# Vision block: patch embedding, state-space mixer, MLP and eight-expert mixture

A Trainium2 kernel in raw Bass, and a series of changes to it. Each change is traced through the code, then its result is given.

The kernel embeds 576 patch tokens, normalises them, runs a state-space mixer over six groups of up to three images, then an MLP and a mixture of eight experts. The Tensor engine forms every matrix product and transpose in eight PSUM banks, which are reused under several names such as `TILE_BANK`, `PROJ_RING`, `SEG`, `G` and `XT`. The Scalar engine evaluates the activation functions and takes many results out of PSUM, the Vector engine does elementwise work and statistics, and Pool does powers, masks and the low parts of some split weights. Each engine runs its own instruction queue. Counting semaphores order both the data and the reuse of each bank.

## The inputs

The reference program's inputs, by name, type and shape:

~~~text
x: float32 [16, 3, 96, 96]
L0_tok_conv_w: float32 [192, 3, 16, 16]
L0_tok_conv_b: float32 [192]
L0_tok_pos_table: float32 [1024, 192]
L0_attn_norm1_w: float32 [192]
L0_attn_in_proj_W: float32 [192, 1025]
L0_attn_conv_w: float32 [640, 4]
L0_attn_conv_b: float32 [640]
L0_attn_dt_bias: float32 [1]
L0_attn_A_log: float32 [1]
L0_attn_D: float32 [1]
L0_attn_ssm_norm_w: float32 [384]
L0_attn_out_proj_W: float32 [384, 192]
L0_attn_norm2_w: float32 [192]
L0_attn_mlp_W1: float32 [192, 768]
L0_attn_mlp_W2: float32 [768, 192]
L0_ffn_Wg: float32 [192, 8]
L0_ffn_W1: float32 [8, 192, 384]
L0_ffn_b1: float32 [8, 384]
L0_ffn_W2: float32 [8, 384, 192]
L0_ffn_b2: float32 [8, 192]
~~~

## The kernel

This version passes the check below. Parts that the changes do not touch are left out, as marked.

~~~python
from contextlib import ExitStack
import concourse.bass as bass
from concourse import mybir
ALU = mybir.AluOpType
ACT = mybir.ActivationFunctionType
F32 = mybir.dt.float32
F32R = mybir.dt.float32r
U32 = mybir.dt.uint32
P = 128
IMAGES, LENGTH = 16, 36
T = IMAGES * LENGTH
D = 192
REST = D - P
PATCH_CHUNKS = 768 // P
INNER = 384
IC = INNER // P
STATE = 128
TAPS = 4
PROJ = 2 * INNER + 2 * STATE + 1
FF = 768
FC = FF // P
EXPERTS = 8
HID = 384
HC = HID // P
EPS = 1e-5
TILES = [(k * P, min(P, T - k * P)) for k in range((T + P - 1) // P)]
NT = len(TILES)
HALF_TILES = [range(0, 2), range(2, NT)]
HALVES = [(0, 2 * P), (2 * P, T - 2 * P)]
PER = 3
GROUP = PER * LENGTH
GROUPS = [(g * GROUP, min(GROUP, T - g * GROUP)) for g in range((T + GROUP - 1) // GROUP)]
NG = len(GROUPS)
FULL = T // GROUP
LAST = T - FULL * GROUP
B_, C_, X0 = 0, 1, 2
CONV_SRC = [3, 4, 0, 1, 2]
PROJ_COL = [INNER + P * s for s in CONV_SRC] + [P * j for j in range(IC)]
NQ = len(CONV_SRC)
ITEMS = [(0, 0), (1, 0), (2, 0), (3, 0), (0, 1), (1, 1), (2, 1), (3, 1)] + \
    [(q, h) for q in range(4, NQ + IC) for h in range(2)]
V_CONVW = 0
V_CONVB = V_CONVW + NQ * TAPS
# ... lines 44 to 47 left out
V_SSM = V_N2C + 1
V_DTB = V_SSM + IC
V_ALOG = V_DTB + 1
V_D = V_ALOG + 1
V_WGA = V_D + 1
V_WGC = V_WGA + EXPERTS
V_ALL = V_WGC + EXPERTS
EXPERT_W1 = 2 * HID
EXPERT_W2 = HC * D
SPREAD = 32 + EXPERTS
def build(nc, patches, posbias, vectors, in_proj, out_proj, mlp1, mlp2, first, second, b2, out):
    with ExitStack() as ctx:
        def sb(name, shape, dt=F32):
            return ctx.enter_context(nc.sbuf_tensor(name, shape, dt))
        def sem(name):
            return ctx.enter_context(nc.semaphore(name))
        bank = [ctx.enter_context(nc.psum_tensor(f"bank{i}", [P, 512], F32)) for i in range(8)]
        TILE_BANK = bank[0:5]
        WORK = bank[5:8]
        TURN = [(bank[0][:, 0:256], bank[1][0:REST, 0:256]), (bank[2][:, 0:320], bank[3][0:REST, 0:320])]
        PROJ_RING = [bank[5], bank[6], bank[7], bank[1]]
        DT_ROW = [bank[4][0:1, 0:256], bank[0][0:1, 0:320]]
        DT_COL = bank[2]
        SUMS = [bank[5], bank[6]]
        SEG = [bank[4], bank[2]]
        G = [bank[3], bank[0]]
        LAST_ITEMS = [bank[4], bank[2]]
        XT = [bank[1], bank[3], bank[0], bank[7]]
        WEIGHT1 = [bank[5], bank[6]]
        GATE_T = [(0, 512, bank[3]), (512, T, bank[4])]
        def scan_pair(n, m, first_bank, second_bank):
            return first_bank[0:m, n * GROUP:n * GROUP + m] if n < 4 else \
                second_bank[0:m, (n - 4) * GROUP:(n - 4) * GROUP + m]
# ... lines 81 to 153 left out
        gate_rows = nc.dram_tensor("gate_rows", (EXPERTS, T), F32).ap()
# ... lines 155 to 210 left out
        MLP_UPS = 2 * FC
        UPS = 2 * HC
        LAG = 2
        PERIODS = EXPERTS - 2
        def w1_at(e):
            return 1 if isinstance(e, int) and e == 0 else e * 2
        def w2_at(e):
            return 2 * e + 2 if isinstance(e, int) and e == EXPERTS - 1 else e * 2 + 3
        POW_U, POW_X, POW_3, POW_4, POW_2 = 0, 2, (4, 6), (5, 7), 7
        def work(n):
            return WORK[n % len(WORK)]
        def item_bank(n):
            return PROJ_RING[n % 4] if n < len(ITEMS) - 2 else LAST_ITEMS[n - len(ITEMS) + 2]
        def covering(k):
            return -(-(TILES[k][0] + TILES[k][1]) // GROUP)
# ... lines 226 to 250 left out
            def gate_weights(e, landed):
                sp.dma_start(cb[:, e * T:(e + 1) * T], gate_rows[e:e + 1, :].broadcast_to([P, T]))\
                    .then_inc(landed, 16)
# ... lines 254 to 277 left out
        def _(pool):
            own = [0]
            def link(ins):
                own[0] += 1
                ins.then_inc(pool_own, 1)
                pool.wait_ge(pool_own, own[0])
            g = nc.gpsimd
            def power(t, a, b):
                g.tensor_tensor(t[:, a:b], t[:, a:b], minus_half[:, 0:b - a], ALU.pow).then_inc(power_done, 1)
            link(g.memset(ident[:, :], 0.0))
# ... lines 288 to 302 left out
            g.memset(b2s[:, :, :].bitcast(F32), 0.0).then_inc(b2_zeroed, 1)
            pool.wait_ge(ld_vec, 16)
            pool.wait_ge(consts, 6)
            g.tensor_scalar(skip[:, :], ident[0:GROUP, 0:GROUP], vec[0:GROUP, V_D:V_D + 1], 0.0, ALU.mult,
                            ALU.add).then_inc(skip_ready, 1)
            for n, tiles in enumerate(HALF_TILES):
                pool.wait_ge(base_ready, n + 1)
                power(ustd, tiles.start, tiles.stop)
            power(rstd, 0, NT)
            pool.wait_ge(power_done, POW_X + 1)
            pool.wait_ge(ld_b2, 32)
            pool.wait_ge(b2_zeroed, 1)
            for row in (0, 32):
                g.tensor_scalar(b2s[row:row + EXPERTS, 0, :], b2_sb[row:row + EXPERTS, :], 1.0, 0.0, ALU.mult,
                                ALU.add).then_inc(b2_hi, 1)
            pool.wait_ge(b2_hi, 2)
            g.tensor_tensor(b2s[0:EXPERTS, 1, :], b2_sb[0:EXPERTS, :], b2s[0:EXPERTS, 0, :].bitcast(F32),
                            ALU.subtract).then_inc(b2_ready, 1)
            pool.wait_ge(ld_m1, 16)
            for j, col in enumerate((V_N2A, V_N2C)):
                n2 = vec[:, col:col + 1]
                g.tensor_scalar(m1_h[:, j, :], w_m1[:, j, :], n2, 0.0, ALU.mult, ALU.add).then_inc(m1_hi, 1)
                pool.wait_ge(m1_hi, j + 1)
                link(g.tensor_scalar(w_m1[:, j, :], w_m1[:, j, :], n2, 0.0, ALU.mult, ALU.add))
                g.tensor_tensor(m1_l[:, j, :], w_m1[:, j, :], m1_h[:, j, :].bitcast(F32), ALU.subtract)\
                    .then_inc(m1_lo, 1)
            pool.wait_ge(da_in, 1)
            for n in range(4):
                g.tensor_scalar(da_after[:, n, :], after[:, :], da[:, n:n + 1], 0.0, ALU.mult, ALU.add)\
                    .then_inc(da_ready, 1)
            pool.wait_ge(exp_done, 3)
            g.tensor_tensor(decay[:, 0:FULL, :], decay[:, 0:FULL, :],
                            upto[:, :].rearrange("r (a c) -> r a c", a=1).broadcast_to([GROUP, FULL, GROUP]),
                            ALU.mult).then_inc(decay_done, 1)
            g.tensor_tensor(decay[0:LAST, FULL, 0:LAST], decay[0:LAST, FULL, 0:LAST], upto[0:LAST, 0:LAST],
                            ALU.mult).then_inc(decay_done, 1)
            for n, (t0, m) in enumerate(GROUPS):
                pool.wait_ge(mix_raw, n + 1)
                g.tensor_tensor(mix[0:m, n, 0:m], mix[0:m, n, 0:m], skip[0:m, 0:m], ALU.add)\
                    .then_inc(mix_done, 1)
            pool.wait_ge(ld_m2, 16)
            g.tensor_scalar(m2[:, :, 0, :], w_m2[:, :, :], 1.0, 0.0, ALU.mult, ALU.add).then_inc(m2_hi, 1)
            pool.wait_ge(m2_hi, 1)
            g.tensor_tensor(m2[:, :, 1, :], w_m2[:, :, :], m2[:, :, 0, :].bitcast(F32), ALU.subtract)\
                .then_inc(m2_lo, 1)
            def squares_added(n):
                t0, m = GROUPS[n]
                pool.wait_ge(yz_sq, n + 1)
                total = yz2[:, 0, t0:t0 + m]
                link(g.tensor_tensor(total, total, yz2[:, 1, t0:t0 + m], ALU.add))
                g.tensor_tensor(total, total, yz2[:, 2, t0:t0 + m], ALU.add).then_inc(yz_sum, 1)
            def mlp_factors(n):
                tiles = HALF_TILES[n]
                pool.wait_ge(ss4_done, tiles.stop)
                t = ss4[:, tiles.start:tiles.stop]
                link(g.tensor_scalar(t, t, 1.0 / D, EPS, ALU.mult, ALU.add))
                power(ss4, tiles.start, tiles.stop)
            for n in range(4):
                squares_added(n)
            pool.wait_ge(ss3_base, 1)
            power(ss3, 0, 2)
            squares_added(4)
            squares_added(5)
            mlp_factors(0)
            pool.wait_ge(ss3_most, 1)
            pool.wait_ge(ss3_base, 2)
            power(ss3, 2, NT)
            mlp_factors(1)
            def low1(s, count):
                pool.wait_ge(ex_hi, count)
                g.tensor_tensor(e1_l[s][:, :, :].rearrange("p a n -> p (a n)"), w_e1[s][:, 0:EXPERT_W1],
                                e1_h[s][:, :, :].rearrange("p a n -> p (a n)").bitcast(F32),
                                ALU.subtract).then_inc(ex_lo, 1)
            def low2(s, count):
                pool.wait_ge(ex_hi, count)
                g.tensor_tensor(e2[s][:, :, 1, :], w_e2[s][:, :, :], e2[s][:, :, 0, :].bitcast(F32),
                                ALU.subtract).then_inc(ex_lo, 1)
            low1(0, 1)
            low1(1, 2)
            low2(0, 3)
            for n, tiles in enumerate(HALF_TILES):
                pool.wait_ge(base_ready, 3 + n)
                power(rstd, tiles.start, tiles.stop)
            low1(0, w1_at(2))
            low2(1, w2_at(1))
            pool.wait_ge(zeroed, 1)
            pool.wait_ge(cwT_copy, 2)
            g.tensor_scalar(cs[0:EXPERTS, :], cwT, 1.0, 0.0, ALU.mult, ALU.add).then_inc(cwT_hi, 1)
            pool.wait_ge(cwT_hi, 1)
            g.tensor_tensor(cs[32:SPREAD, :], cwT, cs[0:EXPERTS, :].bitcast(F32), ALU.subtract)\
                .then_inc(cwT_lo, 1)
            pool.wait_ge(cwT_lo, 1)
            low1(1, w1_at(3))
            low2(0, w2_at(2))
# ... lines 397 to 402 left out
        def _(act):
            a = nc.scalar
            own = [0]
            def link(ins):
                own[0] += 1
                ins.then_inc(act_own, 1)
                act.wait_ge(act_own, own[0])
            a.preload_act_table_set("natural_log_exp_and_others")
            act.wait_ge(ld_vec, 16)
            a.activation(exp_a[:, :], vec[0:GROUP, V_ALOG:V_ALOG + 1], ACT.Exp).then_inc(a_ready, 1)
            act.wait_ge(ld_in, 16)
            for j, v in enumerate((V_N1A, V_N1C)):
                a.activation(in_h[:, j, :], w_in[:, j, :], ACT.Copy, scale=vec[:, v:v + 1]).then_inc(in_hi, 1)
            act.wait_ge(ld_out, 16)
            for c in range(IC):
                a.activation(out_h[:, c, :], w_out[:, c, :], ACT.Copy,
                             scale=vec[:, V_SSM + c:V_SSM + c + 1]).then_inc(out_hi, 1)
            def turn_high(n):
                t0, m = HALVES[n % 2]
                srcA, srcB = TURN[n % 2]
                act.wait_ge(turned, n + 1)
                a.copy(xa_h[:, t0:t0 + m], srcA).then_inc(turned_hi, 1)
                a.copy(xc[0:REST, t0:t0 + m], srcB).then_inc(turned_hi, 1)
            def take_item(n):
                q, h = ITEMS[n]
                t0, m = HALVES[h]
                src = item_bank(n)[:, 0:m]
                act.wait_ge(proj_done, n + 1)
                if q >= NQ:
                    a.activation(zs[:, q - NQ, t0:t0 + m], src, ACT.Silu).then_inc(proj_used, 1)
                    return
                w = V_CONVW + CONV_SRC[q] * TAPS + TAPS - 1
                b = V_CONVB + CONV_SRC[q]
                a.copy(xraw[:, q, t0:t0 + m], src)
                a.activation(conv[:, q, t0:t0 + m], src, ACT.Identity, scale=vec[:, w:w + 1],
                             bias=vec[:, b:b + 1]).then_inc(proj_used, 1)
            turn_high(0)
            take_item(0)
            take_item(1)
            turn_high(1)
            for n in range(2, 6):
                take_item(n)
            act.wait_ge(dtr_done, 1)
            for (t0, m), src in zip(HALVES, DT_ROW):
                a.copy(dt_row[:, t0:t0 + m], src).then_inc(dtr_read, 1)
            take_item(6)
            take_item(7)
            act.wait_ge(dt_in, 1)
            link(a.activation(dt_abs[:, :], dtv[:, :], ACT.Abs))
            link(a.activation(dt_exp[:, :], dt_abs[:, :], ACT.Exp, scale=-1.0))
            a.activation(dt_ln[:, :], dt_exp[:, :], ACT.Ln, bias=1.0).then_inc(dt_soft, 1)
            take_item(8)
            take_item(9)
            act.wait_ge(seg_done, 1)
            a.activation(decay[:, 0:4, :].rearrange("p g t -> p (g t)"), SEG[0][0:GROUP, 0:4 * GROUP],
                         ACT.Exp).then_inc(exp_done, 1)
            act.wait_ge(seg_done, 2)
            a.activation(decay[:, 4, :], SEG[1][0:GROUP, 0:GROUP], ACT.Exp).then_inc(exp_done, 1)
            a.activation(decay[0:LAST, FULL, 0:LAST], SEG[1][0:LAST, GROUP:GROUP + LAST], ACT.Exp)\
                .then_inc(exp_done, 1)
            a.preload_act_table_set("silu_and_others")
            def silu(q):
                act.wait_ge(conv_done, q + 1)
                a.activation(conv[:, q, :], conv[:, q, :], ACT.Silu).then_inc(silu_done, 1)
            silu(B_)
            silu(C_)
            silu(X0)
            silu(X0 + 1)
            take_item(10)
            take_item(11)
            silu(X0 + 2)
            take_item(12)
            take_item(13)
            for n in range(0, NG, 2):
                m = GROUPS[n][1]
                act.wait_ge(xt_done, n + 1)
                a.copy(xt[0:m, n, :], XT[n % 4][0:m, 0:INNER]).then_inc(xt_even, 1)
                if n < 4:
                    take_item(14 + n // 2)
            a.preload_act_table_set("gelu_and_others")
            for n, (t0, m) in enumerate(GROUPS):
                act.wait_ge(yz_done, n + 1)
                a.activation(yz2[:, :, t0:t0 + m], yz[:, :, t0:t0 + m], ACT.Square).then_inc(yz_sq, 1)
                a.copy(yz_h[:, :, t0:t0 + m], yz[:, :, t0:t0 + m]).then_inc(yz_hi, 1)
            for k, (t0, m) in enumerate(TILES):
                act.wait_ge(res_done, k + 1)
                if k:
                    act.wait_ge(ss4_done, k)
                a.activation(squares[0:m, :], res[0:m, k, :], ACT.Square, accum_out=ss4[0:m, k:k + 1])\
                    .then_inc(ss4_done, 1)
                if k == NT - 2:
                    turn_high(2)
            def gelu(bk, chunk, h, ups, bias):
                t0, m = HALVES[h]
                act.wait_ge(up_done, ups)
                a.activation(hid[:, chunk, t0:t0 + m], bk[:, 0:m], ACT.Gelu, bias=bias)\
                    .then_inc(up_used, 1)
            def high1(s, loads):
                act.wait_ge(ld_e1[s], loads)
                a.copy(e1_h[s][:, :, :].rearrange("p a n -> p (a n)"), w_e1[s][:, 0:EXPERT_W1])\
                    .then_inc(ex_hi, 1)
            def high2(s, loads):
                act.wait_ge(ld_e2[s], loads)
                a.copy(e2[s][:, :, 0, :], w_e2[s][:, :, :]).then_inc(ex_hi, 1)
            for n in range(MLP_UPS):
                gelu(work(n), n % FC, n // FC, n + 1, 0.0)
# ... lines 509 to 516 left out
            def expert_gelu(s, j, ups):
                h, c = divmod(j, HC)
                gelu(work(j), s * HC + c, h, ups, w_e1[s][:, EXPERT_W1 + c:EXPERT_W1 + c + 1])
            def expert_high(s, j, before):
                h, c = divmod(j, HC)
                t0, m = HALVES[h]
                if isinstance(before, int) and before == 0:
                    act.wait_ge(up_used, MLP_UPS + j + 1 if h == 0 else MLP_UPS + UPS + j - HC + 1)
                else:
                    act.wait_ge(scaled, before + (j + 1 - UPS))
                a.copy(hid_h[:, s * HC + c, t0:t0 + m], hid[:, s * HC + c, t0:t0 + m]).then_inc(hid_hi, 1)
            turn_high(4)
            for j in range(2 * HC):
# ... lines 530 to 532 left out
            expert_high(0, 0, 0)
            act.wait_ge(gate_done, 1)
            for (t0, m), bk in zip(HALVES, (bank[1], bank[4])):
                a.copy(scoreT[:, t0:t0 + m], bk[0:EXPERTS, 0:m]).then_inc(gate_read, 1)
            expert_high(0, 1, 0)
            expert_gelu(0, HC, MLP_UPS + UPS + 1)
            expert_high(0, 2, 0)
            expert_gelu(0, HC + 1, MLP_UPS + UPS + 2)
            act.wait_ge(gap_done, 1)
            a.activation(th[:, :], gap[:, :], ACT.Tanh, scale=0.5).then_inc(th_done, 1)
            expert_gelu(0, HC + 2, MLP_UPS + UPS + 3)
            for j in range(HC):
                expert_gelu(1, HC + j, MLP_UPS + UPS + HC + j + 1)
                expert_high(0, HC + j, 0)
            act.wait_ge(cwT_done, 1)
            for t0, t1, bk in GATE_T:
                a.copy(cwT[:, t0:t1], bk[0:EXPERTS, 0:t1 - t0]).then_inc(cwT_copy, 1)
            expert_high(1, 0, UPS)
            high1(0, 32)
# ... lines 552 to 556 left out
            def expert(s, before, loads1, loads2, lag=LAG):
                for j in range(UPS + lag):
                    if j < UPS:
                        expert_gelu(s, j, before + (MLP_UPS + j + 1))
                    if j >= lag:
                        expert_high(s, j - lag, before)
                    if j == 2 and loads1 is not None:
                        high1(1 - s, loads1)
                    if j == 4:
                        high2(s, loads2)
# ... lines 567 to 572 left out
        def _(dve):
            v = nc.vector
            own = [0]
            def step(ins):
                own[0] += 1
                ins.then_inc(dve_own, 1)
            def link(ins):
                step(ins)
                dve.wait_ge(dve_own, own[0])
# ... lines 582 to 585 left out
            link(v.tensor_copy(wg_h[:, :, :], wg))
            v.tensor_tensor(wg_l[:, :, :], wg, wg_h[:, :, :].bitcast(F32), ALU.subtract).then_inc(wg_ready, 1)
            for j, (w, r) in enumerate(((V_N1A, P), (V_N1C, REST))):
                dve.wait_ge(in_hi, j + 1)
                v.scalar_tensor_tensor(in_l[0:r, j, :], w_in[0:r, j, :], vec[0:r, w:w + 1],
                                       in_h[0:r, j, :].bitcast(F32), ALU.mult, ALU.subtract).then_inc(in_lo, 1)
            def add_bias(a, b):
                link(v.tensor_tensor(pos[:, a + 1:b + 1, :], pos[:, a + 1:b + 1, :],
                                     pos[:, 0:1, :].broadcast_to([P, b - a, D]), ALU.add))
            dve.wait_ge(ld_pos, 16)
            add_bias(0, 2)
            def embed(k):
                m = TILES[k][1]
                dve.wait_ge(tok_done, k + 1)
                v.tensor_tensor(h0[0:m, k, :], TILE_BANK[k][0:m, 0:D], pos[0:m, k + 1, :], ALU.add)\
                    .then_inc(h0_done, 1)
            def embed_stats(k, last):
                m = TILES[k][1]
                dve.wait_ge(h0_done, k + 1)
                link(v.bn_stats(stats[0:m, k, :], h0[0:m, k, :]))
                ins = v.bn_aggr(mv[0:m, k, :], stats[0:m, k, :])
                (link if last else step)(ins)
            def embed_base(tiles):
                a, b = tiles.start, tiles.stop
                v.tensor_scalar(ustd[:, a:b], mv[:, a:b, 1], 1.0 + EPS, EPS * EPS, ALU.mult, ALU.add)\
                    .then_inc(base_ready, 1)
            def embed_rows(n):
                dve.wait_ge(power_done, POW_U + n + 1)
                for k in HALF_TILES[n]:
                    m = TILES[k][1]
                    v.tensor_scalar(rows[0:m, k, :], h0[0:m, k, :], mv[0:m, k, 0:1], ustd[0:m, k:k + 1],
                                    ALU.subtract, ALU.mult).then_inc(rows_done, 1)
            def turn_low(n):
                t0, m = HALVES[n % 2]
                srcA, srcB = TURN[n % 2]
                dve.wait_ge(turned_hi, 2 * n + 1)
                v.tensor_tensor(xa_l[:, t0:t0 + m], srcA, xa_h[:, t0:t0 + m].bitcast(F32), ALU.subtract)\
                    .then_inc(turned_lo, 1)
                dve.wait_ge(turned_hi, 2 * n + 2)
                v.tensor_tensor(xc[REST:P, t0:t0 + m], srcB, xc[0:REST, t0:t0 + m].bitcast(F32),
                                ALU.subtract).then_inc(turned_lo, 1)
            embed(0)
            embed(1)
            embed_stats(0, False)
            embed_stats(1, True)
            embed_base(HALF_TILES[0])
            dve.wait_ge(ld_pos_rest, 16)
            add_bias(2, NT)
            embed(2)
            embed_stats(2, False)
            embed_rows(0)
            embed(3)
            embed(4)
            for k in (3, 4):
# ... lines 640 to 652 left out
            for k, (t0, m) in enumerate(TILES[0:2]):
                v.tensor_scalar(xln[0:m, k, :], h0[0:m, k, :], mv[0:m, k, 0:1], rstd[0:m, k:k + 1],
                                ALU.subtract, ALU.mult).then_inc(xln_done, 1)
            turn_low(1)
            for k in range(2, NT):
                m = TILES[k][1]
                v.tensor_scalar(xln[0:m, k, :], h0[0:m, k, :], mv[0:m, k, 0:1], rstd[0:m, k:k + 1],
                                ALU.subtract, ALU.mult).then_inc(xln_done, 1)
            for c in range(IC):
                dve.wait_ge(out_hi, c + 1)
                v.scalar_tensor_tensor(out_l[:, c, :], w_out[:, c, :], vec[:, V_SSM + c:V_SSM + c + 1],
                                       out_h[:, c, :].bitcast(F32), ALU.mult, ALU.subtract).then_inc(out_lo, 1)
            def tap(qs, items, k):
                for n, (q, item) in enumerate(zip(qs, items)):
# ... lines 667 to 669 left out
                    if k == 1:
                        dve.wait_ge(proj_used, item)
                    else:
                        dve.wait_ge(tapped, tap_count[q])
# ... lines 674 to 698 left out
            for n in range(4, NG):
                v.tensor_scalar(da_after[:, n, :], after[:, :], da[:, n:n + 1], None, ALU.mult)\
                    .then_inc(da_rest, 1)
            for k in range(1, TAPS):
                tap((X0, X0 + 1), (7, 8), k)
            for k in range(1, TAPS):
                tap((X0 + 2,), (10,), k)
            for n, (t0, m) in enumerate(GROUPS):
                dve.wait_ge(g_done, 1 if n < 4 else 2)
                dve.wait_ge(decay_done, 2 if n == FULL else 1)
                v.scalar_tensor_tensor(mix[0:m, n, 0:m], scan_pair(n, m, G[0], G[1]), dt[0:m, n:n + 1],
                                       decay[0:m, n, 0:m], ALU.mult, ALU.mult).then_inc(mix_raw, 1)
            for n in range(1, NG, 2):
                m = GROUPS[n][1]
                dve.wait_ge(xt_done, n + 1)
                v.tensor_copy(xt[0:m, n, :], XT[n % 4][0:m, 0:INNER]).then_inc(xt_odd, 1)
            dve.wait_ge(xln_done, NT)
            dve.wait_ge(proj_used, len(ITEMS))
            def residual(k):
                m = TILES[k][1]
                dve.wait_ge(power_done, POW_3[0 if k in HALF_TILES[0] else 1])
                dve.wait_ge(out_done, k + 1)
                v.scalar_tensor_tensor(res[0:m, k, :], TILE_BANK[k][0:m, 0:D], ss3[0:m, k:k + 1],
                                       xln[0:m, k, :], ALU.mult, ALU.add).then_inc(res_done, 1)
            for n in range(NG + 2):
# ... lines 724 to 729 left out
                if 1 <= n <= NG:
                    t0, m = GROUPS[n - 1]
                    dve.wait_ge(yz_hi, n)
                    v.tensor_tensor(yz_l[:, :, t0:t0 + m], yz[:, :, t0:t0 + m],
                                    yz_h[:, :, t0:t0 + m].bitcast(F32), ALU.subtract).then_inc(yz_lo, 1)
                if n == NG - 2:
                    dve.wait_ge(ss3_sum, 1)
                    v.tensor_scalar(ss3[:, 0:2], SUMS[0][:, 0:2], 1.0 / INNER, EPS, ALU.mult, ALU.add)\
                        .then_inc(ss3_base, 1)
                if n == NG:
                    residual(0)
# ... lines 741 to 745 left out
            v.tensor_scalar(ss3[0:m, NT - 1:NT], SUMS[1][0:m, NT - 3:NT - 2], 1.0 / INNER, EPS, ALU.mult,
                            ALU.add).then_inc(ss3_base, 1)
            def mlp_rows(n):
                dve.wait_ge(power_done, POW_4[n])
                for k in HALF_TILES[n]:
                    m = TILES[k][1]
                    v.tensor_scalar(rows[0:m, k, :], res[0:m, k, :], ss4[0:m, k:k + 1], None, ALU.mult)\
                        .then_inc(rows_done, 1)
# ... lines 754 to 759 left out
            def split_hidden(n):
                h, c = divmod(n, FC)
                t0, m = HALVES[h]
                dve.wait_ge(up_used, n + 1)
                link(v.tensor_copy(hid_h[:, c, t0:t0 + m], hid[:, c, t0:t0 + m]))
                v.tensor_tensor(hid_l[:, c, t0:t0 + m], hid[:, c, t0:t0 + m],
                                hid_h[:, c, t0:t0 + m].bitcast(F32), ALU.subtract).then_inc(hid_split, 1)
            for n in range(MLP_UPS):
                split_hidden(n)
                if n == 2:
                    turn_low(3)
            def second_residual(k):
                m = TILES[k][1]
                dve.wait_ge(mlp_done, k + 1)
                v.tensor_tensor(acc[0:m, k, :], TILE_BANK[k][0:m, 0:D], h0[0:m, k, :], ALU.add)\
                    .then_inc(h1_half, 1)
                dve.wait_ge(h1_half, k + 1)
                v.tensor_tensor(acc[0:m, k, :], TILE_BANK[k][0:m, D:2 * D], acc[0:m, k, :], ALU.add)\
                    .then_inc(h1_done, 1)
                dve.wait_ge(h1_done, k + 1)
                link(v.bn_stats(stats[0:m, k, :], acc[0:m, k, :]))
                link(v.bn_aggr(mv[0:m, k, :], stats[0:m, k, :]))
            def second_base(tiles):
                a, b = tiles.start, tiles.stop
                v.tensor_scalar(rstd[:, a:b], mv[:, a:b, 1], EPS, None, ALU.add).then_inc(base_ready, 1)
            def expert_rows(n):
                dve.wait_ge(power_done, POW_2 + n + 1)
                for k in HALF_TILES[n]:
                    m = TILES[k][1]
                    v.tensor_scalar(rows[0:m, k, :], acc[0:m, k, :], mv[0:m, k, 0:1], rstd[0:m, k:k + 1],
                                    ALU.subtract, ALU.mult).then_inc(rows_done, 1)
# ... lines 791 to 801 left out
            def weigh(e, s, j, before):
                h, c = divmod(j, HC)
                t0, m = HALVES[h]
                if not isinstance(e, int):
                    weight = cb[:, bass.ds(e * T + t0, m)]
                elif e == 1:
                    weight = WEIGHT1[h][:, 0:m]
                else:
                    weight = cb[:, e * T + t0:e * T + t0 + m]
                dve.wait_ge(up_used, before + (MLP_UPS + j + 1))
                v.tensor_tensor(hid[:, s * HC + c, t0:t0 + m], hid[:, s * HC + c, t0:t0 + m], weight,
                                ALU.mult).then_inc(scaled, 1)
            def expert_low(s, j, before):
                h, c = divmod(j, HC)
                t0, m = HALVES[h]
                dve.wait_ge(hid_hi, before + (j + 1))
                v.tensor_tensor(hid_l[:, s * HC + c, t0:t0 + m], hid[:, s * HC + c, t0:t0 + m],
                                hid_h[:, s * HC + c, t0:t0 + m].bitcast(F32), ALU.subtract)\
                    .then_inc(hid_split, 1)
# ... lines 821 to 858 left out
            def combine(k):
                m = TILES[k][1]
                dve.wait_ge(y0_done, k + 1)
                dve.wait_ge(cw_done, 1)
                v.scalar_tensor_tensor(acc[0:m, k, :], TILE_BANK[k][0:m, 0:D], cw[0:m, k, 0:1],
                                       acc[0:m, k, :], ALU.mult, ALU.add).then_inc(y0_half, 1)
            def combine_rest(k):
                m = TILES[k][1]
                dve.wait_ge(y0_half, k + 1)
                v.scalar_tensor_tensor(acc[0:m, k, :], TILE_BANK[k][0:m, D:2 * D], cw[0:m, k, 0:1],
                                       acc[0:m, k, :], ALU.mult, ALU.add).then_inc(y0_used, 1)
# ... lines 870 to 885 left out
            def expert(e, s, before):
                for j in range(UPS + LAG):
                    if j < UPS:
                        weigh(e, s, j, before)
                    if j >= LAG:
                        expert_low(s, j - LAG, before)
# ... lines 892 to 907 left out
        def _(pe):
            mm = nc.tensor.matmul
            turn_to = nc.tensor.transpose
            for c in range(PATCH_CHUNKS):
                pe.wait_ge(ld_patch[c], 16)
                for k, (t0, m) in enumerate(TILES):
                    ins = mm(TILE_BANK[k][0:m, 0:D], pt[:, c, t0:t0 + m], pt[:, c, T:T + D],
                             start=(c == 0), stop=(c == PATCH_CHUNKS - 1))
                    if c == PATCH_CHUNKS - 1:
                        ins.then_inc(tok_done, 1)
            def turn(n):
                at0, width = HALVES[n % 2]
                toA, toB = TURN[n % 2]
                for k in HALF_TILES[n % 2]:
                    t0, m = TILES[k]
                    at = t0 - at0
                    pe.wait_ge(rows_done, NT * (n // 2) + k + 1)
                    turn_to(toA[:, at:at + m], rows[0:m, k, 0:P], ident[0:m, 0:m])
                    ins = turn_to(toB[:, at:at + m], rows[0:m, k, P:D], ident[0:m, 0:m])
                ins.then_inc(turned, 1)
            def product192(dst, w_h, w_l, c0, n, t0, m):
                wah, wch = w_h[:, 0, c0:c0 + n], w_h[:, 1, c0:c0 + n]
                wal, wcl = w_l[:, 0, c0:c0 + n], w_l[0:REST, 1, c0:c0 + n]
                mm(dst, wah, xa_h[:, t0:t0 + m], start=True, stop=False)
                mm(dst, wah, xa_l[:, t0:t0 + m], start=False, stop=False)
                mm(dst, wal, xa_h[:, t0:t0 + m], start=False, stop=False)
                mm(dst, wch, xc[:, t0:t0 + m], start=False, stop=False)
                return mm(dst, wcl, xc[0:REST, t0:t0 + m], start=False, stop=True)
            def item(n):
                q, h = ITEMS[n]
                t0, m = HALVES[h]
                if 4 <= n < len(ITEMS) - 2:
                    pe.wait_ge(proj_used, n - 3)
                product192(item_bank(n)[:, 0:m], in_h, in_l, PROJ_COL[q], P, t0, m).then_inc(proj_done, 1)
            pe.wait_ge(consts, 6)
            turn(0)
            pe.wait_ge(in_lo, 2)
            pe.wait_ge(turned_lo, 2)
            item(0)
            item(1)
# ... lines 948 to 961 left out
            ins.then_inc(dtc_done, 1)
            item(8)
            item(9)
            item(10)
            item(11)
            for n, (t0, m) in enumerate(GROUPS):
                if n < 4:
                    pe.wait_ge(da_ready, n + 1)
                else:
                    pe.wait_ge(da_rest, n - 3)
                ins = mm(scan_pair(n, m, SEG[0], SEG[1]), da_after[0:m, n, 0:m], upto[0:m, 0:m],
                         start=True, stop=True)
                if n in (3, NG - 1):
                    ins.then_inc(seg_done, 1)
            item(12)
            item(13)
            pe.wait_ge(exp_done, 3)
            item(14)
            item(15)
            pe.wait_ge(silu_done, 2)
            for n, (t0, m) in enumerate(GROUPS):
                ins = mm(scan_pair(n, m, G[0], G[1]), conv[:, B_, t0:t0 + m], conv[:, C_, t0:t0 + m],
                         start=True, stop=True)
                if n in (3, NG - 1):
                    ins.then_inc(g_done, 1)
            pe.wait_ge(silu_done, NQ)
            for n, (t0, m) in enumerate(GROUPS):
                if n in (0, 3):
                    pe.wait_ge(proj_used, 12)
                elif n in (1, 2):
                    pe.wait_ge(mix_raw, 4 if n == 1 else NG)
                else:
                    pe.wait_ge(xt_odd if n % 2 else xt_even, 1)
                for c in range(IC):
                    ins = turn_to(XT[n % 4][0:m, c * P:(c + 1) * P], conv[:, X0 + c, t0:t0 + m], ident[:, :])
                ins.then_inc(xt_done, 1)
            def mixed(n):
                t0, m = GROUPS[n]
                pe.wait_ge(xt_odd if n % 2 else xt_even, n // 2 + 1)
                if n == 2:
                    pe.wait_ge(xt_odd, 2)
                pe.wait_ge(mix_done, n + 1)
                if n >= 3:
                    pe.wait_ge(yz_done, n - 2)
                for c in range(IC):
                    ins = mm(work(n)[:, c * m:(c + 1) * m], xt[0:m, n, c * P:(c + 1) * P],
                             mix[0:m, n, 0:m], start=True, stop=True)
                ins.then_inc(y_done, 1)
            def square_sums(n):
                pe.wait_ge(yz_done, n + 4)
                for at, k in enumerate(HALF_TILES[n]):
                    t0, m = TILES[k]
                    pe.wait_ge(yz_sum, covering(k))
                    ins = mm(SUMS[n][0:m, at:at + 1], yz2[:, 0, t0:t0 + m], ones[:, :], start=True, stop=True)
                ins.then_inc(ss3_sum, 1)
            def output(k):
                t0, m = TILES[k]
                pe.wait_ge(yz_lo, covering(k))
                dst = TILE_BANK[k][0:m, 0:D]
                for c in range(IC):
                    mm(dst, yz_h[:, c, t0:t0 + m], out_h[:, c, :], start=(c == 0), stop=False)
                    mm(dst, yz_h[:, c, t0:t0 + m], out_l[:, c, :], start=False, stop=False)
                    ins = mm(dst, yz_l[:, c, t0:t0 + m], out_h[:, c, :], start=False, stop=(c == IC - 1))
                ins.then_inc(out_done, 1)
            pe.wait_ge(proj_used, len(ITEMS) - 2)
            for n in range(4):
                mixed(n)
            pe.wait_ge(proj_used, len(ITEMS))
            pe.wait_ge(xt_even, NG // 2)
            pe.wait_ge(xt_odd, NG // 2)
            pe.wait_ge(mix_raw, NG)
            pe.wait_ge(out_lo, IC)
            output(0)
            mixed(4)
            output(1)
            square_sums(0)
            mixed(5)
            output(2)
            output(3)
            square_sums(1)
            output(4)
            turn(2)
            def down(k, w, chunks, chunk0, start, stop):
                t0, m = TILES[k]
                both, high = TILE_BANK[k][0:m, 0:2 * D], TILE_BANK[k][0:m, 0:D]
                for c in range(chunks):
                    pair = w[:, c, :, :].rearrange("p a n -> p (a n)")
                    mm(both, hid_h[:, chunk0 + c, t0:t0 + m], pair, start=start and c == 0, stop=False)
                    ins = mm(high, hid_l[:, chunk0 + c, t0:t0 + m], w[:, c, 0, :], start=False,
                             stop=stop and c == chunks - 1)
                return ins
            pe.wait_ge(m1_lo, 2)
            pe.wait_ge(turned_lo, 6)
            for n in range(MLP_UPS):
# ... lines 1056 to 1061 left out
                if n >= 3:
                    pe.wait_ge(up_used, n - 2)
                product192(work(n)[:, 0:m], m1_h, m1_l, c * P, P, t0, m).then_inc(up_done, 1)
            pe.wait_ge(m2_lo, 1)
            for k in range(NT):
                if k == NT - 1:
                    turn(4)
                pe.wait_ge(hid_split, FC if k in HALF_TILES[0] else 2 * FC)
                down(k, m2, FC, 0, True, True).then_inc(mlp_done, 1)
            def gate(h, bk):
                t0, m = HALVES[h]
                return product192(bk[0:EXPERTS, 0:m], wg_h, wg_l, 0, EXPERTS, t0, m)
            def up(s, j, before):
                h, c = divmod(j, HC)
                t0, m = HALVES[h]
                pe.wait_ge(up_used, before + (MLP_UPS + j - 2))
                product192(work(j)[:, 0:m], e1_h[s], e1_l[s], c * P, P, t0, m).then_inc(up_done, 1)
            pe.wait_ge(wg_ready, 1)
            pe.wait_ge(turned_lo, 10)
# ... lines 1081 to 1087 left out
            pe.wait_ge(turned_lo, 12)
            gate(1, bank[4]).then_inc(gate_done, 1)
            up(0, HC, HC)
            pe.wait_ge(gate_read, 2)
# ... lines 1092 to 1111 left out
            def up_all(s, before, split):
                pe.wait_ge(ex_lo, split)
                for j in range(UPS):
                    up(s, j, before)
            def down_all(s, before, split, start=False, stop=False, done=None):
                pe.wait_ge(ex_lo, split)
                for k in range(NT):
                    if k in (0, HALF_TILES[1].start):
                        pe.wait_ge(hid_split, before + (MLP_UPS + (HC if k == 0 else UPS)))
                    if start and done is None:
                        pe.wait_ge(y0_used, k + 1)
                    ins = down(k, e2[s], HC, s * HC, start, stop)
                    if done is not None:
                        ins.then_inc(done, 1)
# ... lines 1126 to 1142 left out
def _position_ids():
    import numpy as np
    side, n = 32, 6
    boundaries = np.arange(1.0 / side, 1.0, 1.0 / side, dtype=np.float32)
    frac = np.arange(0.0, 1.0 - 1e-06, 1.0 / n, dtype=np.float32)
    at = np.searchsorted(boundaries, frac, side="right")
    return (at[:, None] * side + at).reshape(-1)
def kernel(**inputs):
# ... lines 1151 to 1154 left out
    def spread(v):
        return np.broadcast_to(np.reshape(v, (1, -1)), (P, np.size(v)))
    def twice(w):
        rest = w[P:D]
        return np.stack([w[0:P], np.concatenate([rest, rest])], axis=1)
    def chunked(w):
        return np.reshape(w, (-1, P, w.shape[1])).transpose(1, 0, 2)
    patches = x["x"].reshape(IMAGES, 3, 6, 16, 6, 16).transpose(1, 3, 5, 0, 2, 4)
    patches = patches.reshape(PATCH_CHUNKS, P, T)
    tok_w = x["L0_tok_conv_w"].reshape(D, PATCH_CHUNKS, P).transpose(1, 2, 0)
    pos = x["L0_tok_pos_table"][_position_ids()]
    pos = np.concatenate([pos] * IMAGES + [np.zeros((NT * P - T, D), np.float32)])
    posbias = np.concatenate([np.broadcast_to(x["L0_tok_conv_b"], (P, 1, D)), chunked(pos)], axis=1)
    column = lambda v: np.reshape(v, (P, 1))
    vectors = np.concatenate([
        np.reshape(x["L0_attn_conv_w"], (NQ, P, TAPS)).transpose(1, 0, 2).reshape(P, NQ * TAPS),
        np.reshape(x["L0_attn_conv_b"], (NQ, P)).T,
        twice(x["L0_attn_norm1_w"][:, None])[:, :, 0],
        twice(x["L0_attn_norm2_w"][:, None])[:, :, 0],
# ... lines 1174 to 1193 left out
    for name, a in arrays.items():
        sent[f"in_{name}"] = np.ascontiguousarray(a)
        args.append(nc.dram_tensor(f"in_{name}", a.shape, mybir.dt.from_np(a.dtype), kind="ExternalInput").ap())
    args.append(nc.dram_tensor("out_0", (T, D), F32, kind="ExternalOutput").ap())
# ... lines 1198 to 1201 left out
~~~

## The check

Each version is built for the chip and then run in the instruction-level simulator with its race detector on. The run must end, and the outputs must be finite and agree with the reference within bounds. A version can fail by a data race (a PSUM bank conflict among them), a semaphore race, a deadlock, NaN or inf, wrong values, a read of memory that it has not written, or a refusal by the build. The simulator fills memory that was never written with NaN and refuses most reads of bytes that still belong to an earlier tile.

## Change 1, to the kernel above

~~~diff
--- before.py
+++ after.py
@@ -454,11 +454,11 @@
             take_item(8)
             take_item(9)
             act.wait_ge(seg_done, 1)
-            a.activation(decay[:, 0:4, :].rearrange("p g t -> p (g t)"), SEG[0][0:GROUP, 0:4 * GROUP],
+            a.activation(decay[:, 0:4, :].rearrange("p g t -> p (g t)"), bank[3][0:GROUP, 0:4 * GROUP],
                          ACT.Exp).then_inc(exp_done, 1)
             act.wait_ge(seg_done, 2)
-            a.activation(decay[:, 4, :], SEG[1][0:GROUP, 0:GROUP], ACT.Exp).then_inc(exp_done, 1)
-            a.activation(decay[0:LAST, FULL, 0:LAST], SEG[1][0:LAST, GROUP:GROUP + LAST], ACT.Exp)\
+            a.activation(decay[:, 4, :], bank[0][0:GROUP, 0:GROUP], ACT.Exp).then_inc(exp_done, 1)
+            a.activation(decay[0:LAST, FULL, 0:LAST], bank[0][0:LAST, GROUP:GROUP + LAST], ACT.Exp)\
                 .then_inc(exp_done, 1)
             a.preload_act_table_set("silu_and_others")
             def silu(q):
@@ -466,19 +466,16 @@
                 a.activation(conv[:, q, :], conv[:, q, :], ACT.Silu).then_inc(silu_done, 1)
             silu(B_)
             silu(C_)
-            silu(X0)
-            silu(X0 + 1)
-            take_item(10)
-            take_item(11)
-            silu(X0 + 2)
-            take_item(12)
-            take_item(13)
+            for n in range(10, 14):
+                take_item(n)
+            for c in range(IC):
+                silu(X0 + c)
+            take_item(14)
+            take_item(15)
             for n in range(0, NG, 2):
                 m = GROUPS[n][1]
                 act.wait_ge(xt_done, n + 1)
-                a.copy(xt[0:m, n, :], XT[n % 4][0:m, 0:INNER]).then_inc(xt_even, 1)
-                if n < 4:
-                    take_item(14 + n // 2)
+                a.copy(xt[0:m, n, :], XT[0][0:m, 0:INNER]).then_inc(xt_even, 1)
             a.preload_act_table_set("gelu_and_others")
             for n, (t0, m) in enumerate(GROUPS):
                 act.wait_ge(yz_done, n + 1)
~~~

On the Scalar engine, the change takes the `decay` exponentials from `bank[3]` and `bank[0]`, moves the last `take_item` calls ahead of the `xt` copies, and copies `xt` from `XT[0]`. Two things are to be checked: whether the segment sums lie in those banks when `seg_done` is raised, and whether every even group's transpose lies in `XT[0]` when `xt_done` admits its copy.

The Tensor engine writes the segment sums with `scan_pair(n, m, SEG[0], SEG[1])`, and `SEG` is `[bank[4], bank[2]]`. The first exponential now reads `bank[3][0:GROUP, 0:4 * GROUP]`, which is 108 partitions by 432 columns, once `seg_done` is 1. Earlier uses of `bank[3]` are `TILE_BANK[3]`, with columns 0 to 191, and the second half of `TURN[1]`, with 64 partitions and columns 0 to 319. `G[0]` is also `bank[3]`, but its products stand behind `pe.wait_ge(exp_done, 3)`, which counts these very exponentials. Columns 320 to 431 are therefore unwritten when the Scalar engine reads them. On a chip the bank would return leftover bits, and `decay` would still be wrong.

`XT` is `[bank[1], bank[3], bank[0], bank[7]]`, and the transposes still go to `XT[n % 4]`. Groups 0 and 4 lie in `XT[0]`, but group 2 lies in `XT[2]`, which is `bank[0]`. The copy for group 2 would take another group's transpose. That second fault stands later on the same Scalar queue, so the read of `bank[3]` is met first.

Verdict: it reads memory that it has not written, or goes out of bounds.

Result: the version read memory that it had not written, or went out of bounds.

~~~text
RuntimeError: Attempt to read data for psum tensor bank3 (id: 4) accessed memory that's partially uninitialized
~~~

## Change 2, to the kernel above

~~~diff
--- before.py
+++ after.py
@@ -998,8 +998,6 @@
             def mixed(n):
                 t0, m = GROUPS[n]
                 pe.wait_ge(xt_odd if n % 2 else xt_even, n // 2 + 1)
-                if n == 2:
-                    pe.wait_ge(xt_odd, 2)
                 pe.wait_ge(mix_done, n + 1)
                 if n >= 3:
                     pe.wait_ge(yz_done, n - 2)
@@ -1023,10 +1021,9 @@
                     mm(dst, yz_h[:, c, t0:t0 + m], out_l[:, c, :], start=False, stop=False)
                     ins = mm(dst, yz_l[:, c, t0:t0 + m], out_h[:, c, :], start=False, stop=(c == IC - 1))
                 ins.then_inc(out_done, 1)
-            pe.wait_ge(proj_used, len(ITEMS) - 2)
+            pe.wait_ge(proj_used, len(ITEMS))
             for n in range(4):
                 mixed(n)
-            pe.wait_ge(proj_used, len(ITEMS))
             pe.wait_ge(xt_even, NG // 2)
             pe.wait_ge(xt_odd, NG // 2)
             pe.wait_ge(mix_raw, NG)
@@ -1039,8 +1036,8 @@
             output(2)
             output(3)
             square_sums(1)
+            turn(2)
             output(4)
-            turn(2)
             def down(k, w, chunks, chunk0, start, stop):
                 t0, m = TILES[k]
                 both, high = TILE_BANK[k][0:m, 0:2 * D], TILE_BANK[k][0:m, 0:D]
@@ -1164,7 +1161,7 @@
     tok_w = x["L0_tok_conv_w"].reshape(D, PATCH_CHUNKS, P).transpose(1, 2, 0)
     pos = x["L0_tok_pos_table"][_position_ids()]
     pos = np.concatenate([pos] * IMAGES + [np.zeros((NT * P - T, D), np.float32)])
-    posbias = np.concatenate([np.broadcast_to(x["L0_tok_conv_b"], (P, 1, D)), chunked(pos)], axis=1)
+    posbias = np.concatenate([chunked(pos), np.broadcast_to(x["L0_tok_conv_b"], (P, 1, D))], axis=1)
     column = lambda v: np.reshape(v, (P, 1))
     vectors = np.concatenate([
         np.reshape(x["L0_attn_conv_w"], (NQ, P, TAPS)).transpose(1, 0, 2).reshape(P, NQ * TAPS),
~~~

The change replaces two Tensor-engine waits with an earlier full `proj_used` wait, moves `turn(2)` ahead of `output(4)`, and places the bias after the position rows in `posbias`. Two things are to be checked: whether `mixed(2)` writes `bank[7]` only after the Vector engine has copied `XT[3]`, and whether `add_bias` and `embed` index `pos` in the order `posbias` now has.

`work(2)` is `bank[7]`, and `XT[3]` is `bank[7]` too. The Vector engine copies group 1 and then group 3 out of `XT`, raising `xt_odd` to 1 and 2. `mixed(2)` now waits for `xt_even` 2 and `mix_done` 3. `xt_even` and `proj_used` 16 are Scalar counts. `mix_done` follows `mix_raw`, and all six `mix_raw` products precede the odd copies on the Vector queue. The Tensor engine's strongest wait on the odd copies so far is `xt_odd` 1, at `mixed(1)` and at the transpose of group 5; `mixed(3)` asks for 2 one call too late. So `mixed(2)` can write `bank[7]` while group 3 is being copied out of it. PSUM — Partial Sum Buffer in the Trainium skill says two engines on one bank and quadrant collide without arbitration.

`posbias` now holds the position chunks at 0 to 4 and the bias at 5. `add_bias` still adds `pos[:, 0:1, :]`, and `embed` still reads `pos[:, k + 1, :]`, so tile 0 gets chunk 1 plus chunk 0. That second fault shows only in values compared after the run; the bank conflict arises during it.

Verdict: it fails with a data race.

Result: the version failed with a data race.

~~~text
PsumBankConflict: PSUM bank conflict (core 0): PE WRITE(bank7) and the earlier DVE READ(bank7) both use PSUM bank 7, partitions 0-31, and nothing orders them: the earlier instruction is DVE instruction #78 and engine PE is only synchronized with DVE instructions through #77. Two engines may not access one 2048-byte PSUM bank within the same 32-partition quadrant at the same time, reads included and whether or not their bytes overlap (here partitions 0-107 on DVE and 0-127 on PE): the bank is one single-ported RAM per partition and the hardware does not arbitrate. On trn2 the NEFF runs to completion and NRT reports TRAINIUM_NC_ERROR_TYPE_PSUM_COLLISION (NRT_EXEC_COMPLETED_WITH_ERR, code 1004), a colliding read can return corrupted data and a colliding Activation or DVE write is mostly dropped; measured for every pairing of a PE write, an Activation read or write and a DVE read or write in one block, clean across quadrants and across banks. Order the two with a semaphore wait, or put them on different banks. (neuron-cc's scheduler fences such pairs, in a pass concourse does not run; Tile serializes the accesses to each PSUM bank.)
[cut]
~~~

## Change 3, to the kernel above

~~~diff
--- before.py
+++ after.py
@@ -484,6 +484,8 @@
                 act.wait_ge(yz_done, n + 1)
                 a.activation(yz2[:, :, t0:t0 + m], yz[:, :, t0:t0 + m], ACT.Square).then_inc(yz_sq, 1)
                 a.copy(yz_h[:, :, t0:t0 + m], yz[:, :, t0:t0 + m]).then_inc(yz_hi, 1)
+            act.wait_ge(ld_m2, 16)
+            a.copy(m2[:, :, 0, :], w_m2[:, :, :]).then_inc(m2_hi, 1)
             for k, (t0, m) in enumerate(TILES):
                 act.wait_ge(res_done, k + 1)
                 if k:
@@ -589,15 +591,13 @@
                 dve.wait_ge(in_hi, j + 1)
                 v.scalar_tensor_tensor(in_l[0:r, j, :], w_in[0:r, j, :], vec[0:r, w:w + 1],
                                        in_h[0:r, j, :].bitcast(F32), ALU.mult, ALU.subtract).then_inc(in_lo, 1)
-            def add_bias(a, b):
-                link(v.tensor_tensor(pos[:, a + 1:b + 1, :], pos[:, a + 1:b + 1, :],
-                                     pos[:, 0:1, :].broadcast_to([P, b - a, D]), ALU.add))
             dve.wait_ge(ld_pos, 16)
-            add_bias(0, 2)
+            link(v.tensor_tensor(pos[:, 0:NT, :], pos[:, 0:NT, :],
+                                 pos[:, NT:NT + 1, :].broadcast_to([P, NT, D]), ALU.add))
             def embed(k):
                 m = TILES[k][1]
                 dve.wait_ge(tok_done, k + 1)
-                v.tensor_tensor(h0[0:m, k, :], TILE_BANK[k][0:m, 0:D], pos[0:m, k + 1, :], ALU.add)\
+                v.tensor_tensor(h0[0:m, k, :], TILE_BANK[k][0:m, 0:D], pos[0:m, k, :], ALU.add)\
                     .then_inc(h0_done, 1)
             def embed_stats(k, last):
                 m = TILES[k][1]
@@ -629,8 +629,6 @@
             embed_stats(0, False)
             embed_stats(1, True)
             embed_base(HALF_TILES[0])
-            dve.wait_ge(ld_pos_rest, 16)
-            add_bias(2, NT)
             embed(2)
             embed_stats(2, False)
             embed_rows(0)
~~~

The change adds a Scalar-engine copy of `w_m2` into `m2` that raises `m2_hi`, and replaces both `add_bias` calls with one addition reading the bias at index `NT`. Two things are to be checked: whether `m2[:, :, 0, :]` has ordered writers and `m2_hi` one meaning, and whether `pos` holds the bias at `NT` with all its rows landed after `ld_pos`.

The new Scalar copy and Pool's `g.tensor_scalar(m2[:, :, 0, :], ...)` write the same bytes, both after `ld_m2` 16, and each raises `m2_hi` by 1. `pool.wait_ge(m2_hi, 1)` is met by Pool's own increment, since the Scalar copy stands behind `yz_done` 6, and so behind `mixed(5)`, `square_sums(0)` and the third `yz_sum` increment, which Pool raises after its subtraction. The count ends at 2. The Scalar copy stands behind the `yz_done` waits, long after the embedding.

`pos` has `NT + 1`, or six, rows. The kernel touched rows 0 to 2 after `ld_pos` and rows 3 to 5 only after `dve.wait_ge(ld_pos_rest, 16)`. The new addition reads rows 0 to 5 and writes rows 0 to 4 behind `dve.wait_ge(ld_pos, 16)` alone. DMA: Bandwidth & Descriptors in the Trainium skill says completion is not FIFO per issuing engine, and `ld_pos` at 16 does not show that the later load, counted by `ld_pos_rest`, has landed. The addition therefore races with the load counted by `ld_pos_rest`. It stands before `embed(0)`.

The host line for `posbias` also still puts the bias at index 0, so row `NT` holds position chunk 4; that would show only in the values.

Verdict: it fails with a data race.

Result: the version failed with a data race.

~~~text
RaceCondition: Single-core race (core 0)
READ(pos) without proper synchronization with prior op WRITE(pos) that updates ld_pos_rest to 16, but this READ only waited on ld_pos_rest >= 0. The prior op is SDMA packets on HWDGE queue of SP (qSPDynamicHW) engines 0,1,2,3,4,5,6,7,8,9,10,11,12,13,14,15 (#9 on engine 0).
Prior Instruction I-61 :  SP DMACopy out=[dt.float32@pos_set+576:[[1152, 128], [1, 576]]] in=[dt.float32@in_posbias_set+576:[[1152, 128], [1, 576]]] queue=qSPDynamicHW mode=Copy oob_is_err=True cce_op=AluOpType.bypass single_packet=False ant_dge_precooked=True  update:S[ld_pos_rest]+=16
[cut]
~~~
